# A change to a kernel

A Trainium2 kernel in Tile for eight cores. Each change is traced through the code before it is run; then its result is given, and at the end why.

## The inputs

From the reference program:

~~~python
kernel_name = 'mk_xattn_seq_d2_seqx_r4_f786ad'
~~~

The reference program's inputs, by name, type and shape, before any split over the cores:

~~~text
x: bfloat16 [16, 112, 256]
ctx_768: bfloat16 [16, 375, 192]
L0_xattn_Wq1: bfloat16 [256, 1024]
L0_xattn_Wk1: bfloat16 [256, 1024]
L0_xattn_Wv1: bfloat16 [256, 1024]
L0_xattn_Wo1: bfloat16 [1024, 256]
L0_xattn_bo1: bfloat16 [256]
L0_xattn_Wq2: bfloat16 [256, 1024]
L0_xattn_Wk2: bfloat16 [192, 1024]
L0_xattn_Wv2: bfloat16 [192, 1024]
L0_xattn_Wo2: bfloat16 [1024, 256]
L0_xattn_bo2: bfloat16 [256]
L0_xattn_Wp: bfloat16 [256, 2048]
L0_xattn_bp: bfloat16 [2048]
L0_xattn_Wf: bfloat16 [1024, 256]
L0_xattn_bf: bfloat16 [256]
L0_xattn_g1: bfloat16 [256]
L0_xattn_b1: bfloat16 [256]
L0_xattn_g2: bfloat16 [256]
L0_xattn_b2: bfloat16 [256]
L0_xattn_g3: bfloat16 [256]
L0_xattn_b3: bfloat16 [256]
L1_xattn_Wq: bfloat16 [256, 256]
L1_xattn_bq: bfloat16 [256]
L1_xattn_Wk: bfloat16 [192, 256]
L1_xattn_bk: bfloat16 [256]
L1_xattn_Wv: bfloat16 [192, 256]
L1_xattn_bv: bfloat16 [256]
L1_xattn_Wo: bfloat16 [256, 256]
L1_xattn_bo: bfloat16 [256]
L1_xattn_ln_g: bfloat16 [256]
L1_xattn_ln_b: bfloat16 [256]
L1_xattn_W1: bfloat16 [256, 1024]
L1_xattn_b1: bfloat16 [1024]
L1_xattn_W2: bfloat16 [1024, 256]
L1_xattn_b2: bfloat16 [256]
~~~

## The kernel

This version passes the check below.

~~~python
import contextlib
from concourse import bass, mybir
from concourse.masks import make_identity
BF = mybir.dt.bfloat16
F32 = mybir.dt.float32
I32 = mybir.dt.int32
AF = mybir.ActivationFunctionType
OP = mybir.AluOpType
ACT = mybir.EngineType.Activation
POOL = mybir.EngineType.Pool
PSUM = bass.MemoryType.PSUM
NB = 2
T = 112
KT = 125
NH = 16
EPS = 1e-5
LO, HI = 1e-25, 1e25
def input_shard_spec():
    ax = ("core_a", "core_b", "hbm")
    return {"x": (ax, None, None), "ctx_768": (ax, None, None)}
def weave(*lists):
    items = []
    for n, l in enumerate(lists):
        for i, f in enumerate(l):
            items.append(((i + 0.5) / len(l), n, i, f))
    for it in sorted(items, key=lambda t: t[:3]):
        it[3]()
def run(*fs):
    for f in fs:
        if isinstance(f, (list, tuple)):
            run(*f)
        else:
            f()
def kernel(tc, ins, outs):
    nc = tc.nc
    out = outs[0]
    W = lambda l, n: ins["L%d_xattn_%s" % (l, n)]
    with contextlib.ExitStack() as es:
        wp = es.enter_context(tc.sbuf_pool(name="w", bufs=1))
        kp = es.enter_context(tc.sbuf_pool(name="work", bufs=2))
        psS = es.enter_context(tc.tile_pool(name="psS", bufs=2, space=PSUM))
        psV = es.enter_context(tc.tile_pool(name="psV", bufs=2, space=PSUM))
        psM = es.enter_context(tc.tile_pool(name="psM", bufs=2, space=PSUM))
        x_bf = wp.tile([T, NB, 256], BF, name="x_bf")
        nc.sync.dma_start(out=x_bf[:], in_=ins["x"].rearrange("b t f -> t b f"))
        ctx = wp.tile([KT, NB, 3, 192], BF, name="ctx")
        nc.sync.dma_start(out=ctx[:], in_=ins["ctx_768"].rearrange("b (k p) f -> p b k f", p=KT))
        rowsA = wp.tile([8, 128], BF, name="rowsA")
        for i, n in enumerate(("g1", "b1", "g2", "b2")):
            nc.sync.dma_start(out=rowsA[2 * i:2 * i + 2, :], in_=W(0, n).rearrange("(c p) -> c p", p=128))
        def loadw(l, n):
            w = W(l, n)
            kk, m = w.shape
            if kk == 192:
                t = wp.tile([128, 2, m], BF, name="w%d%s" % (l, n))
                for f in range(2):
                    nc.sync.dma_start(out=t[:, f, :], in_=w[64 * f:64 * f + 128, :])
                return t
            t = wp.tile([128, kk // 128, m], BF, name="w%d%s" % (l, n))
            nc.sync.dma_start(out=t[:], in_=w.rearrange("(k p) m -> p k m", p=128))
            return t
        wk2 = loadw(0, "Wk2")
        wq1 = loadw(0, "Wq1")
        wk1 = loadw(0, "Wk1")
        wv1 = loadw(0, "Wv1")
        wv2 = loadw(0, "Wv2")
        wo1 = loadw(0, "Wo1")
        wq2 = loadw(0, "Wq2")
        wo2 = loadw(0, "Wo2")
        lwk = loadw(1, "Wk")
        lwv = loadw(1, "Wv")
        wpp = loadw(0, "Wp")
        wf = loadw(0, "Wf")
        lwq = loadw(1, "Wq")
        lwo = loadw(1, "Wo")
        lw1 = loadw(1, "W1")
        lw2 = loadw(1, "W2")
        mhalf = wp.tile([128, 2], F32, name="mhalf")
        nc.vector.memset(mhalf[:], -0.5)
        warm = wp.tile([128, 2], F32, name="warm")
        nc.scalar.activation(warm[:], mhalf[:], AF.Exp)
        ident = wp.tile([128, 128], BF, name="ident")
        make_identity(nc, ident[:])
        mask = wp.tile([128, 2, T], BF, name="mask")
        iot = wp.tile([128, 1], I32, name="iot")
        nc.gpsimd.iota(iot[:], pattern=[[0, 1]], base=0, channel_multiplier=1)
        def make_mask():
            modd_i = wp.tile([128, 1], I32, name="modd_i")
            nc.vector.tensor_scalar(modd_i[:], iot[:], 4, 1, OP.logical_shift_right, OP.bitwise_and)
            modd = wp.tile([128, 1], F32, name="modd")
            nc.vector.tensor_copy(modd[:], modd_i[:])
            nc.vector.memset(mask[:], 1.0)
            nc.vector.tensor_scalar(mask[:, 1, :], mask[:, 1, :], modd[:], None, OP.mult)
            nc.vector.tensor_tensor(out=mask[:, 0, :], in0=mask[:, 0, :], in1=mask[:, 1, :], op=OP.subtract)
        later = [("bp", 0, 16), ("bq", 1, 2), ("bk", 1, 2), ("b1", 1, 8), ("g3", 0, 2), ("b3", 0, 2),
                 ("ln_g", 1, 2), ("ln_b", 1, 2), ("bv", 1, 2)]
        rows = wp.tile([128, 128], BF, name="rows")
        zer = wp.tile([128, 512], BF, name="zer")
        nc.vector.memset(zer[:].bitcast(F32), 0.0)
        nc.vector.memset(rows[:].bitcast(F32), 0.0)
        col = {("g1", 0): 0, ("b1", 0): 2, ("g2", 0): 4, ("b2", 0): 6}
        r = 0
        for n, l, c in later:
            col[(n, l)] = 8 + r
            r += c
        def load_rows():
            for n, l, c in later:
                r = col[(n, l)] - 8
                nc.gpsimd.dma_start(out=rows[r:r + c, :], in_=W(l, n).rearrange("(c p) -> c p", p=128))
        nrow = r
        vcol = wp.tile([128, 8 + nrow], F32, name="vcol")
        def vc(n, l, i):
            c = col[(n, l)] + i
            return vcol[:, c:c + 1]
        def vcolA():
            pt = psM.tile([128, 8], BF, name="mm")
            nc.tensor.transpose(pt[:], rowsA[:], ident[:8, :8])
            nc.vector.tensor_copy(vcol[:, 0:8], pt[:])
        def vcolB():
            pt = psM.tile([128, 128], BF, name="mm")
            nc.tensor.transpose(pt[:], rows[:], ident[:])
            nc.vector.tensor_copy(vcol[:, 8:8 + nrow], pt[:, 0:nrow])
        def bias_mm(ps, n, l, i, cnt, cols, start):
            c = col[(n, l)] + i - 8
            nc.tensor.matmul(ps, rows[:], ident[:, c:c + cnt].unsqueeze(2).broadcast_to([128, cnt, cols]), start=start, stop=False, skip_group_check=True)
        ctxT = wp.tile([128, 2, NB, 384], BF, name="ctxT")
        nc.vector.memset(ctxT[0:64, 1, :, :].rearrange("p b s -> p (b s)").bitcast(F32), 0.0)
        nc.vector.memset(ctxT[:, 0, :, 375:384], 0.0)
        nc.vector.memset(ctxT[64:128, 1, :, 375:384], 0.0)
        k1 = [wp.tile([128, 8, 128], BF, name="k1_%d" % b) for b in range(NB)]
        PB = [wp.tile([128, 3, NH, 128], BF, name="P%d" % b) for b in range(NB)]
        Vs1 = [wp.tile([T, NH, 65], BF, name="Vs1_%d" % b) for b in range(NB)]
        Vs2 = wp.tile([KT, NB, 3, NH, 65], BF, name="Vs2")
        Vs3 = wp.tile([KT, NB, 3, NH, 17], BF, name="Vs3")
        for b in range(NB):
            nc.vector.memset(k1[b][:, :, T:128], 0.0)
            nc.vector.memset(Vs1[b][:, :, 64:65], 1.0)
        for b in range(NB):
            nc.vector.memset(PB[b][:, 0, :, T:128], 0.0)
        for b in range(NB):
            nc.vector.memset(PB[b][:, 1:3, :, T:128].rearrange("p a b c -> p (a b) c"), 0.0)
        nc.vector.memset(Vs2[:, :, :, :, 64:65].rearrange("p a k b c -> p (a k b) c"), 1.0)
        nc.vector.memset(Vs3[:, :, :, :, 16:17].rearrange("p a k b c -> p (a k b) c"), 1.0)
        bc = {}
        def bcasts():
            for l, n in ((0, "bo1"), (0, "bo2"), (0, "bf"), (1, "bo"), (1, "b2")):
                t = wp.tile([T, 256], BF, name="bc%d%s" % (l, n))
                nc.gpsimd.dma_start(out=t[:], in_=W(l, n)[:].unsqueeze(0).broadcast_to([T, 256]))
                bc[(l, n)] = t
        def evac(o, i, eng):
            if eng == "v":
                nc.vector.tensor_copy(o, i)
            else:
                nc.scalar.copy(o, i)
        def ctx_T(b, f):
            pa = psM.tile([128, 3, 128], BF, name="mm")
            for k in range(3):
                nc.tensor.transpose(pa[:, k, :KT], ctx[:, b, k, f * 64:f * 64 + 128], ident[:KT, :KT])
            lo = 64 * f
            evac(ctxT[lo:, f, b, 0:375].rearrange("p (k t) -> p k t", k=3), pa[lo:, :, :KT], "av"[f])
        K2 = wp.tile([128, 8, NB, 384], BF, name="K2")
        K3 = wp.tile([128, 2, NB, 384], BF, name="K3")
        def k_proj2(m, eng):
            ps = psS.tile([128, 2, 512], F32, name="s")
            for f in range(2):
                for b in range(NB):
                    nc.tensor.matmul(ps[:, b, 0:384], wk2[:, f, m * 128:(m + 1) * 128], ctxT[:, f, b, :], start=(f == 0), stop=(f == 1))
            evac(K2[:, m, :, :], ps[:, :, 0:384], eng)
        def k_half2(b, m):
            ps = psM.tile([128, 384], F32, name="mm")
            for f in range(2):
                nc.tensor.matmul(ps[:], wk2[:, f, m * 128:(m + 1) * 128], ctxT[:, f, b, :], start=(f == 0), stop=(f == 1))
            evac(K2[:, m, b, :], ps[:], "v")
        def k_proj3(b, m):
            ps = psM.tile([128, 384], F32, name="mm")
            bias_mm(ps[:].unsqueeze(1), "bk", 1, m, 1, 384, True)
            for f in range(2):
                nc.tensor.matmul(ps[:], lwk[:, f, m * 128:(m + 1) * 128], ctxT[:, f, b, :], start=False, stop=(f == 1), skip_group_check=True)
            evac(K3[:, m, b, :], ps[:], "a")
        def v_half2(b, k, n):
            ps = psM.tile([128, 512], F32, name="mm")
            for f in range(2):
                nc.tensor.matmul(ps[:], ctxT[:, f, b, k * KT:k * KT + 128], wv2[:, f, n * 512:(n + 1) * 512], start=(f == 0), stop=(f == 1))
            evac(Vs2[:, b, k, n * 8:n * 8 + 8, 0:64], ps[:KT, :].rearrange("p (h d) -> p h d", h=8), "v")
        def v_proj2(b, k, eng):
            ps = psS.tile([128, 2, 512], F32, name="s")
            for f in range(2):
                for n in range(2):
                    nc.tensor.matmul(ps[:, n, :], ctxT[:, f, b, k * KT:k * KT + 128], wv2[:, f, n * 512:(n + 1) * 512], start=(f == 0), stop=(f == 1))
            evac(Vs2[:, b, k, :, 0:64], ps[:KT, :, :].rearrange("p n (h d) -> p (n h) d", h=8), eng)
        def v_proj3(b, k, eng):
            ps = psM.tile([128, 256], F32, name="mm")
            for f in range(2):
                nc.tensor.matmul(ps[:], ctxT[:, f, b, k * KT:k * KT + 128], lwv[:, f, :], start=(f == 0), stop=(f == 1))
            evac(Vs3[:, b, k, :, 0:16], ps[:KT, :].rearrange("p (h d) -> p h d", h=NH), eng)
        rdens = wp.tile([T, 3, NB, NH], F32, name="rdens")
        fin = [wp.tile([T, 256], BF, name="fin%d" % b) for b in range(NB)]
        every = [wp.tile([T, 8, 256], BF, name="every%d" % b) for b in range(NB)]
        ones = wp.tile([T, 128], BF, name="ones")
        nc.vector.memset(ones[:], 1.0)
        cnt_i = wp.tile([1, 1], I32, name="cnt_i")
        def check_dens():
            rd = rdens[:].rearrange("p l b h -> p (l b h)")
            ok = wp.tile([T, 3 * NB * NH], F32, name="ok")
            okn = wp.tile([T, 1], F32, name="okn")
            okb = wp.tile([T, 1], BF, name="okb")
            nc.vector.tensor_scalar(ok[:], rd, LO, None, OP.is_ge)
            nc.vector.scalar_tensor_tensor(ok[:], rd, HI, ok[:], OP.is_le, OP.mult)
            nc.vector.tensor_reduce(out=okn[:], in_=ok[:], op=OP.add, axis=mybir.AxisListType.X)
            nc.vector.tensor_copy(okb[:], okn[:])
            pc = psM.tile([128, 1], F32, name="mm")
            nc.tensor.matmul(pc[:], ones[:], okb[:], start=True, stop=True)
            nc.vector.tensor_copy(cnt_i[:], pc[0:1, :])
        def chain(b, kp, bt, guard=False):
            S = {}
            st = {}
            def ln_norm(src):
                s6 = kp.tile([T, 6], F32, name="st" + bt)
                mv = kp.tile([T, 2], F32, name="mv" + bt)
                rs = kp.tile([T, 1], F32, name="rs" + bt)
                nc.vector.bn_stats(s6[:], src)
                nc.vector.bn_aggr(mv[:], s6[:])
                nc.vector.tensor_scalar_add(mv[:, 1:2], mv[:, 1:2], EPS)
                nc.gpsimd.tensor_tensor(out=rs[:], in0=mv[:, 1:2], in1=mhalf[:T, 0:1], op=OP.pow)
                xn = kp.tile([T, 256], BF, name="xn" + bt)
                nc.vector.tensor_scalar(xn[:], src, mv[:, 0:1], rs[:], OP.subtract, OP.mult)
                return xn
            def transp(xn, g=None, bb=None):
                pt = psM.tile([128, 2, T], BF, name="mm")
                dst = kp.tile([128, 2, T], BF, name="xT" + bt)
                for k in range(2):
                    nc.tensor.transpose(pt[:, k, :], xn[:, k * 128:(k + 1) * 128], ident[:T, :T])
                if g is None:
                    evac(dst[:], pt[:], "v")
                else:
                    for k in range(2):
                        nc.vector.tensor_scalar(dst[:, k, :], pt[:, k, :], vc(g[0], g[1], k), vc(bb[0], bb[1], k), OP.mult, OP.add)
                return dst
            def o_proj(OT, w, nk, res, dst):
                ps = psM.tile([T, 256], F32, name="mm")
                for k in range(nk):
                    st["mm"] = nc.tensor.matmul(ps[:], OT[:, k, :], w[:, k, :], start=(k == 0), stop=(k == nk - 1))
                nc.vector.tensor_tensor(out=dst, in0=ps[:], in1=res, op=OP.add)
                return ps
            def resb(src, bias, tag):
                t = kp.tile([T, 256], F32, name="rb" + tag + bt, bufs=1)
                nc.gpsimd.tensor_tensor(out=t[:], in0=src, in1=bias[:], op=OP.add)
                return t
            P = PB[b]
            def proj_step(w, dst, m, eng):
                def f():
                    ps = psM.tile([128, 4, T], F32, name="mm")
                    xT = st["xT"]
                    for j in range(4):
                        for k in range(2):
                            nc.tensor.matmul(ps[:, j, :], w[:, k, (m + j) * 128:(m + j + 1) * 128], xT[:, k, :], start=(k == 0), stop=(k == 1))
                    evac(dst()[:, m:m + 4, 0:T], ps[:], eng)
                return f
            def row_max(heads):
                mx = kp.tile([T, NH], F32, name="mx" + bt)
                for grp in heads:
                    ps = psS.tile([128, 2, 512], F32, name="s")
                    for h, j, l, r, pos in grp:
                        kw = {"tile_position": pos} if pos else {}
                        n = r.shape[1]
                        nc.tensor.matmul(ps[:T, j, 0:n], l, r, start=True, stop=True, **kw)
                    for h, j, l, r, pos in grp:
                        nc.vector.tensor_reduce(out=mx[:, h:h + 1], in_=ps[:T, j, 0:r.shape[1]], op=OP.max, axis=mybir.AxisListType.X)
                mneg = kp.tile([T, 128], BF, name="mneg" + bt)
                nc.vector.memset(mneg[:], 0.0)
                nc.vector.tensor_scalar(mneg[:, 0:NH], mx[:], -1.0, None, OP.mult)
                pt = psM.tile([128, T], BF, name="mm")
                nc.tensor.transpose(pt[:], mneg[:], ident[:T, :T])
                mT = kp.tile([128, T], BF, name="mT" + bt)
                nc.vector.tensor_copy(mT[:], pt[:])
                st["mT"] = mT
            def sub_max(o, h, stop):
                nc.tensor.matmul(o, ident[:, h:h + 1].broadcast_to([128, 128]), st["mT"][:], start=False, stop=stop, skip_group_check=True)
            def max64(kslice, nk, kt_n):
                def f():
                    kf = lambda m: K2[:, m, b, 0:KT * 3] if kt_n == 3 else k1[b][:, m, 0:T]
                    row_max([[(2 * m + j, j, st["q"][j * 64:(j + 1) * 64, m, :], kf(m)[j * 64:(j + 1) * 64, :], None) for j in range(2)]
                             for m in range(8)])
                return f
            def exp_steps(kslice, nk, kt_n):
                def step(k, hf):
                    def f():
                        qT = st["q"]
                        ps = psS.tile([128, 2, 512], F32, name="s")
                        for i in range(4):
                            m = hf * 4 + i
                            for j in range(2):
                                nc.tensor.matmul(ps[:, j, i * T:(i + 1) * T], kslice(m, k)[j * 64:(j + 1) * 64, :],
                                                 qT[j * 64:(j + 1) * 64, m, :], start=(i == 0), stop=(i == 3 and not guard), skip_group_check=True)
                        if guard:
                            for i in range(4):
                                for j in range(2):
                                    sub_max(ps[:, j, i * T:(i + 1) * T], 2 * (hf * 4 + i) + j, i == 3)
                        nc.scalar.activation(P[:nk, k, hf * 8:hf * 8 + 8, 0:T].rearrange("p (j i) q -> p j i q", j=2),
                                             ps[:nk, :, 0:4 * T].rearrange("p j (i q) -> p j i q", i=4), AF.Exp, scale=0.125)
                    return f
                return ([max64(kslice, nk, kt_n)] if guard else []) + [step(k, hf) for hf in range(2) for k in range(kt_n)]
            def pv_steps(li, nk, kt_n, V, engs):
                def mm(g):
                    def f():
                        if g == 0:
                            st["OT"] = kp.tile([128, 8, T], BF, name="OT" + bt, bufs=1)
                        pv = psV.tile([128, 4, 65], F32, name="pv")
                        for i in range(4):
                            m, j = 2 * g + i // 2, i % 2
                            slot = (m // 4) * 8 + j * 4 + m % 4
                            for k in range(kt_n):
                                nc.tensor.matmul(pv[:, i, :], P[:nk, k, slot, :], V(k, 2 * m + j), start=(k == 0), stop=(k == kt_n - 1))
                        rc = rdens[:, li, b, g * 4:g * 4 + 4]
                        nc.vector.reciprocal(rc, pv[:T, :, 64])
                        O = kp.tile([T, 4, 64], BF, name="O" + bt)
                        nc.vector.tensor_tensor(out=O[:], in0=pv[:T, :, 0:64], in1=rc.unsqueeze(2).broadcast_to([T, 4, 64]), op=OP.mult)
                        st["O%d" % g] = O
                    return f
                def tr(g):
                    def f():
                        O = st["O%d" % g]
                        pt = psM.tile([128, 2, T], BF, name="mm")
                        for i in range(2):
                            nc.tensor.transpose(pt[:, i, :], O[:, 2 * i:2 * i + 2, :].rearrange("p a d -> p (a d)"), ident[:T, :T])
                        evac(st["OT"][:, g * 2:g * 2 + 2, :], pt[:], engs[g])
                    return f
                return [mm(0), mm(1), tr(0), mm(2), tr(1), mm(3), tr(2), tr(3)]
            def ln1():
                st["xn"] = ln_norm(x_bf[:, b, :])
            def xt1():
                st["xT"] = transp(st["xn"], ("g1", 0), ("b1", 0))
                st["q"] = kp.tile([128, 8, T], BF, name="q" + bt)
            def v1(n):
                def f():
                    ps = psM.tile([T, 512], F32, name="mm")
                    for k in range(2):
                        nc.tensor.matmul(ps[:], st["xT"][:, k, :], wv1[:, k, n * 512:(n + 1) * 512], start=(k == 0), stop=(k == 1))
                    evac(Vs1[b][:, n * 8:n * 8 + 8, 0:64], ps[:].rearrange("p (h d) -> p h d", h=8), "av"[n])
                return f
            S["ln1"] = [ln1]
            S["xt1"] = [xt1]
            S["qk1"] = [proj_step(wq1, lambda: st["q"], 0, "a"), proj_step(wq1, lambda: st["q"], 4, "v"),
                        proj_step(wk1, lambda: k1[b], 0, "a"), proj_step(wk1, lambda: k1[b], 4, "v")]
            S["v1"] = [v1(0), v1(1)]
            S["exp1"] = exp_steps(lambda m, k: k1[b][:, m, :], T, 1)
            S["pv1"] = pv_steps(0, T, 1, lambda k, h: Vs1[b][:, h, :], "avav")
            def wo_1():
                st["rb"] = resb(x_bf[:, b, :], bc[(0, "bo1")], "1")
                st["x1"] = kp.tile([T, 256], F32, name="x1" + bt, bufs=1)
                o_proj(st["OT"], wo1, 8, st["rb"][:], st["x1"][:])
                st["xn"] = ln_norm(st["x1"][:])
            def ln2():
                st["rb"] = resb(st["x1"][:], bc[(0, "bo2")], "2")
                st["xT"] = transp(st["xn"], ("g2", 0), ("b2", 0))
                st["q"] = kp.tile([128, 8, T], BF, name="q" + bt)
            S["wo1"] = [wo_1, ln2]
            S["q2"] = [proj_step(wq2, lambda: st["q"], 0, "a"), proj_step(wq2, lambda: st["q"], 4, "v")]
            S["exp2"] = exp_steps(lambda m, k: K2[:, m, b, k * KT:k * KT + 128], KT, 3)
            S["pv2"] = pv_steps(1, KT, 3, lambda k, h: Vs2[:, b, k, h, :], "vvvv")
            def wo_2():
                st["x2"] = kp.tile([T, 256], F32, name="x2" + bt, bufs=1)
                o_proj(st["OT"], wo2, 8, st["rb"][:], st["x2"][:])
                st["xn"] = ln_norm(st["x2"][:])
            def ln3():
                st["rb"] = resb(st["x2"][:], bc[(0, "bf")], "3")
                st["xT"] = transp(st["xn"], ("g3", 0), ("b3", 0))
                st["hT"] = kp.tile([128, 8, T], BF, name="hT" + bt, bufs=1)
            S["wo2"] = [wo_2, ln3]
            def glu(m):
                def f():
                    ps = psS.tile([128, 2, 512], F32, name="s")
                    xT = st["xT"]
                    for j in (1, 0):
                        o = ps[:, j, 0:4 * T].rearrange("p (i t) -> p i t", i=4)
                        bias_mm(o, "bp", 0, 8 * j + m, 4, T, True)
                        for i in range(4):
                            c = (m + i + 8 * j) * 128
                            for k in range(2):
                                st["mm"] = nc.tensor.matmul(o[:, i, :], wpp[:, k, c:c + 128], xT[:, k, :], start=False, stop=(k == 1 and i == 3), skip_group_check=True)
                    gt = kp.tile([128, 4 * T], BF, name="gt" + bt)
                    nc.scalar.activation(gt[:], ps[:, 1, 0:4 * T], AF.Gelu)
                    nc.vector.tensor_tensor(out=st["hT"][:, m:m + 4, :].rearrange("p i t -> p (i t)"), in0=ps[:, 0, 0:4 * T], in1=gt[:], op=OP.mult)
                return f
            S["glu"] = [glu(0), glu(4)]
            def wff():
                st["x3"] = kp.tile([T, 256], F32, name="x3" + bt, bufs=1)
                st["xn"] = kp.tile([T, 256], BF, name="xn" + bt)
                st["ps3"] = o_proj(st["hT"], wf, 8, st["rb"][:], st["xn"][:])
            def xt3():
                ps = st["ps3"]
                st["xT"] = transp(st["xn"])
                nc.vector.tensor_tensor(out=st["x3"][:], in0=ps[:], in1=st["rb"][:], op=OP.add)
            def rb4():
                rb = resb(st["x3"][:], bc[(1, "b2")], "4")
                nc.gpsimd.tensor_tensor(out=rb[:], in0=rb[:], in1=bc[(1, "bo")][:], op=OP.add)
                st["rb"] = rb
            def q3():
                qab = kp.tile([128, 2, 2, T], BF, name="qab" + bt, bufs=1)
                ps = psM.tile([128, 2, T], F32, name="mm")
                for m in range(2):
                    for k in range(2):
                        nc.tensor.matmul(ps[:, m, :], lwq[:, k, m * 128:(m + 1) * 128], st["xT"][:, k, :], start=(k == 0), stop=(k == 1))
                for m in range(2):
                    nc.vector.scalar_tensor_tensor(qab[:, m, :, :], ps[:, m, :].unsqueeze(1).broadcast_to([128, 2, T]), vc("bq", 1, m), mask[:], OP.add, OP.mult)
                st["qab"] = qab
            S["wf"] = [wff, xt3, q3]
            S["rb4"] = [rb4]
            def exp3(k, u):
                def f():
                    ps = psS.tile([128, 2, 512], F32, name="s")
                    for m in range(2):
                        for j in range(2):
                            r = 2 * u + j
                            st["mm"] = nc.tensor.matmul(ps[:, j, m * 224:(m + 1) * 224], K3[32 * r:32 * r + 32, m, b, k * KT:k * KT + 128],
                                             st["qab"][32 * r:32 * r + 32, m, :, :].rearrange("p a t -> p (a t)"),
                                             start=(m == 0), stop=(m == 1 and not guard), skip_group_check=True, tile_position=(32 * r, 0))
                    if guard:
                        for m in range(2):
                            for a in range(2):
                                for j in range(2):
                                    sub_max(ps[:, j, m * 224 + a * T:m * 224 + (a + 1) * T], m * 8 + (2 * u + j) * 2 + a, m == 1 and a == 1)
                    nc.scalar.activation(P[:KT, k, u * 8:u * 8 + 8, 0:T].rearrange("p (j i) q -> p j i q", j=2),
                                         ps[:KT, :, 0:4 * T].rearrange("p j (i q) -> p j i q", i=4), AF.Exp, scale=0.25)
                return f
            def max3():
                row_max([[(m * 8 + r * 2 + a, r % 2, st["qab"][32 * r:32 * r + 32, m, a, :], K3[32 * r:32 * r + 32, m, b, 0:KT * 3], (32 * r, 0))
                          for r in (2 * u, 2 * u + 1)] for m in range(2) for u in range(2) for a in range(2)])
            S["exp3"] = ([max3] if guard else []) + [exp3(k, u) for u in range(2) for k in range(3)]
            def pv3(u):
                def f():
                    if u == 0:
                        st["pv"] = psV.tile([128, NH, 17], F32, name="pv")
                    for h in range(NH):
                        m, rr = divmod(h, 8)
                        r, a = divmod(rr, 2)
                        if r // 2 != u:
                            continue
                        slot = r * 4 + m * 2 + a
                        for k in range(3):
                            nc.tensor.matmul(st["pv"][:, h, :], P[:KT, k, slot, :], Vs3[:, b, k, h, :], start=(k == 0), stop=(k == 2))
                return f
            def nrm3():
                pv = st["pv"]
                rc = rdens[:, 2, b, :]
                nc.vector.reciprocal(rc, pv[:T, :, 16])
                O = kp.tile([T, NH, 16], BF, name="O3" + bt, bufs=1)
                nc.vector.tensor_tensor(out=O[:], in0=pv[:T, :, 0:16], in1=rc.unsqueeze(2).broadcast_to([T, NH, 16]), op=OP.mult)
                pt = psM.tile([128, 2, T], BF, name="mm")
                OT = kp.tile([128, 2, T], BF, name="OT3" + bt, bufs=1)
                for k in range(2):
                    nc.tensor.transpose(pt[:, k, :], O[:].rearrange("p h d -> p (h d)")[:, k * 128:(k + 1) * 128], ident[:T, :T])
                for k in range(2):
                    nc.vector.tensor_scalar(OT[:, k, :], pt[:, k, :], vc("bv", 1, k), None, OP.add)
                st["OT3"] = OT
            def wo_3():
                o4 = kp.tile([T, 256], F32, name="o4" + bt, bufs=1)
                o_proj(st["OT3"], lwo, 2, bc[(1, "bo")][:], o4[:])
                st["xn"] = ln_norm(o4[:])
            def ln4():
                st["xT"] = transp(st["xn"], ("ln_g", 1), ("ln_b", 1))
            S["pv3"] = [pv3(0), pv3(1), nrm3, wo_3, ln4]
            def ffn(h):
                def f():
                    if h == 0:
                        st["g4"] = kp.tile([128, 8, T], BF, name="g4" + bt, bufs=1)
                    ps = psM.tile([128, 4, T], F32, name="mm")
                    bias_mm(ps[:], "b1", 1, 4 * h, 4, T, True)
                    for i in range(4):
                        c = (4 * h + i) * 128
                        for k in range(2):
                            nc.tensor.matmul(ps[:, i, :], lw1[:, k, c:c + 128], st["xT"][:, k, :], start=False, stop=(k == 1 and i == 3), skip_group_check=True)
                    nc.scalar.activation(st["g4"][:, 4 * h:4 * h + 4, :], ps[:], AF.Gelu)
                return f
            def out4(h):
                def f():
                    if h == 0:
                        st["po"] = psV.tile([T, 256], F32, name="pv")
                    po = st["po"]
                    if h == 0:
                        for k in range(2):
                            nc.tensor.matmul(po[:], st["OT3"][:, k, :], lwo[:, k, :], start=(k == 0), stop=False)
                    for k in range(4 * h, 4 * h + 4):
                        nc.tensor.matmul(po[:], st["g4"][:, k, :], lw2[:, k, :], start=False, stop=(k == 7))
                    if h == 1:
                        nc.vector.tensor_tensor(out=fin[b][:], in0=po[:], in1=st["rb"][:], op=OP.add)
                return f
            S["ffn"] = [ffn(0), ffn(1), out4(0), out4(1)]
            S["st"] = st
            return S
        def after(ch):
            return tc.issue_after(ch["st"]["mm"].ins)
        A, B = chain(0, kp, "0"), chain(1, kp, "1")
        es2 = contextlib.ExitStack()
        es2.enter_context(tc.manual_schedule(engines={ACT, POOL}))
        pw = psS.tile([128, 2, 512], F32, name="s")
        for i in range(8):
            nc.tensor.matmul(pw[:, i % 2, :], zer[:, 0:128], zer[:], start=True, stop=True)
        run(A["ln1"], B["ln1"], vcolA, A["xt1"], B["xt1"], make_mask, load_rows, bcasts)
        run([lambda b=b, f=f: ctx_T(b, f) for b in range(NB) for f in range(2)])
        kk = [lambda m=m: k_proj2(m, "av"[m % 2]) for m in range(8)]
        vv = [lambda b=b, k=k: v_proj2(b, k, "a") for b in range(NB) for k in range(3)]
        k3 = [lambda b=b, m=m: k_proj3(b, m) for b in range(NB) for m in range(2)]
        v3 = [lambda b=b, k=k: v_proj3(b, k, "v") for b in range(NB) for k in range(3)]
        run(kk[0:4])
        weave(A["qk1"] + A["v1"], B["qk1"] + B["v1"], kk[4:6])
        run(A["exp1"])
        weave(B["exp1"], A["pv1"], kk[6:8])
        run(A["wo1"][0], vv[0])
        weave(B["pv1"], vv[1:3])
        run(A["wo1"][1], A["q2"], vv[3], B["wo1"][0], vv[4], A["exp2"][0], B["wo1"][1], vv[5], vcolB)
        weave(A["exp2"][1:], B["q2"])
        weave(A["pv2"], B["exp2"])
        run(A["wo2"], B["pv2"][0:6], A["glu"][0], B["pv2"][6:8], B["wo2"][0], A["glu"][1])
        with after(A):
            run(k3[0:2])
        run(B["wo2"][1], A["wf"][0])
        with after(A):
            run(k3[2:4])
        run(B["glu"], A["wf"][1:], B["wf"][0], A["exp3"][0], B["wf"][1], A["exp3"][1], B["wf"][2], A["rb4"], B["rb4"])
        run(A["exp3"][2:4])
        with after(A):
            run(v3[0:3])
        run(A["exp3"][4:6])
        with after(A):
            run(v3[3:6])
        weave(A["pv3"], B["exp3"])
        run(B["pv3"][0:3], check_dens, B["pv3"][3])
        with after(B):
            run(A["ffn"][0:2])
        es2.close()
        def tail():
            run(B["pv3"][4], B["ffn"][0], A["ffn"][2], B["ffn"][1], A["ffn"][3], B["ffn"][2:])
        good = nc.values_load(cnt_i[0:1, 0:1], min_val=0, max_val=T * 3 * NB * NH)
        with tc.If(good < T * 3 * NB * NH, preferred_fallthrough_block=False) as guard_if:
            with tc.sbuf_pool(name="redo", bufs=1) as gp:
                for b, ch in ((0, A), (1, B)):
                    G = chain(b, gp, "g", True)
                    for n in ("ln1", "xt1", "qk1", "v1", "exp1", "pv1", "wo1", "q2", "exp2", "pv2", "wo2", "glu", "wf", "exp3", "rb4"):
                        run(G[n])
                    run(G["pv3"][0:4])
                    keep = ["OT3", "rb"]
                    if b == 0:
                        run(G["pv3"][4], G["ffn"][0:2])
                        keep.append("g4")
                    else:
                        keep.append("xn")
                    for n in keep:
                        nc.vector.tensor_copy(ch["st"][n][:], G["st"][n][:])
                tail()
        with guard_if.Else():
            tail()
        with tc.collective(replica_groups=[list(range(8))], shared_outs=[e[:] for e in every], sems=NB) as cc:
            inc = [cc.remote_dma_broadcast_einops(every[b][:], fin[b][:], remote_sem=cc.sems[b], repeat="R p f -> S p R f") for b in range(NB)]
            for b in range(NB):
                cc.wait_inc(cc.sems[b], inc[b], acquire=[every[b][:]])
        for b in range(NB):
            nc.sync.dma_start(out=out.rearrange("(r b) t f -> b t r f", b=NB)[b], in_=every[b][:])
~~~

## The check

Each version is built for the chip and then run in the instruction-level simulator with its race detector on. The run must end, and the outputs must be finite and agree with the reference within bounds. A version can fail by a data race, a semaphore race, a deadlock, NaN or inf, wrong values, a read of memory that it has not written, or a refusal by the build. The simulator fills memory that was never written with NaN and refuses most reads of bytes that still belong to an earlier tile. Tile gives a tile its slot at its first write; tiles of one tag take their slots in the order in which the code first writes them, while other ready work may be reordered; a deadlock over slots is found when the kernel is built.

## Change 1, to the kernel above

~~~diff
--- before.py
+++ after.py
@@ -8,6 +8,7 @@
 OP = mybir.AluOpType
 ACT = mybir.EngineType.Activation
 POOL = mybir.EngineType.Pool
+DVE = mybir.EngineType.DVE
 PSUM = bass.MemoryType.PSUM
 NB = 2
 T = 112
@@ -214,7 +215,7 @@
         def chain(b, kp, bt, guard=False):
             S = {}
             st = {}
-            def ln_norm(src):
+            def ln_stat(src):
                 s6 = kp.tile([T, 6], F32, name="st" + bt)
                 mv = kp.tile([T, 2], F32, name="mv" + bt)
                 rs = kp.tile([T, 1], F32, name="rs" + bt)
@@ -222,9 +223,11 @@
                 nc.vector.bn_aggr(mv[:], s6[:])
                 nc.vector.tensor_scalar_add(mv[:, 1:2], mv[:, 1:2], EPS)
                 nc.gpsimd.tensor_tensor(out=rs[:], in0=mv[:, 1:2], in1=mhalf[:T, 0:1], op=OP.pow)
-                xn = kp.tile([T, 256], BF, name="xn" + bt)
-                nc.vector.tensor_scalar(xn[:], src, mv[:, 0:1], rs[:], OP.subtract, OP.mult)
-                return xn
+                st["ln"] = (src, mv, rs)
+            def ln_norm():
+                src, mv, rs = st["ln"]
+                st["xn"] = kp.tile([T, 256], BF, name="xn" + bt)
+                nc.vector.tensor_scalar(st["xn"][:], src, mv[:, 0:1], rs[:], OP.subtract, OP.mult)
             def transp(xn, g=None, bb=None):
                 pt = psM.tile([128, 2, T], BF, name="mm")
                 dst = kp.tile([128, 2, T], BF, name="xT" + bt)
@@ -290,7 +293,7 @@
                         for i in range(4):
                             m = hf * 4 + i
                             for j in range(2):
-                                nc.tensor.matmul(ps[:, j, i * T:(i + 1) * T], kslice(m, k)[j * 64:(j + 1) * 64, :],
+                                st["mm"] = nc.tensor.matmul(ps[:, j, i * T:(i + 1) * T], kslice(m, k)[j * 64:(j + 1) * 64, :],
                                                  qT[j * 64:(j + 1) * 64, m, :], start=(i == 0), stop=(i == 3 and not guard), skip_group_check=True)
                         if guard:
                             for i in range(4):
@@ -327,7 +330,8 @@
                     return f
                 return [mm(0), mm(1), tr(0), mm(2), tr(1), mm(3), tr(2), tr(3)]
             def ln1():
-                st["xn"] = ln_norm(x_bf[:, b, :])
+                ln_stat(x_bf[:, b, :])
+                ln_norm()
             def xt1():
                 st["xT"] = transp(st["xn"], ("g1", 0), ("b1", 0))
                 st["q"] = kp.tile([128, 8, T], BF, name="q" + bt)
@@ -349,24 +353,24 @@
                 st["rb"] = resb(x_bf[:, b, :], bc[(0, "bo1")], "1")
                 st["x1"] = kp.tile([T, 256], F32, name="x1" + bt, bufs=1)
                 o_proj(st["OT"], wo1, 8, st["rb"][:], st["x1"][:])
-                st["xn"] = ln_norm(st["x1"][:])
+                ln_stat(st["x1"][:])
             def ln2():
                 st["rb"] = resb(st["x1"][:], bc[(0, "bo2")], "2")
                 st["xT"] = transp(st["xn"], ("g2", 0), ("b2", 0))
                 st["q"] = kp.tile([128, 8, T], BF, name="q" + bt)
-            S["wo1"] = [wo_1, ln2]
+            S["wo1"] = [wo_1, ln_norm, ln2]
             S["q2"] = [proj_step(wq2, lambda: st["q"], 0, "a"), proj_step(wq2, lambda: st["q"], 4, "v")]
             S["exp2"] = exp_steps(lambda m, k: K2[:, m, b, k * KT:k * KT + 128], KT, 3)
             S["pv2"] = pv_steps(1, KT, 3, lambda k, h: Vs2[:, b, k, h, :], "vvvv")
             def wo_2():
                 st["x2"] = kp.tile([T, 256], F32, name="x2" + bt, bufs=1)
                 o_proj(st["OT"], wo2, 8, st["rb"][:], st["x2"][:])
-                st["xn"] = ln_norm(st["x2"][:])
+                ln_stat(st["x2"][:])
             def ln3():
                 st["rb"] = resb(st["x2"][:], bc[(0, "bf")], "3")
                 st["xT"] = transp(st["xn"], ("g3", 0), ("b3", 0))
                 st["hT"] = kp.tile([128, 8, T], BF, name="hT" + bt, bufs=1)
-            S["wo2"] = [wo_2, ln3]
+            S["wo2"] = [wo_2, ln_norm, ln3]
             def glu(m):
                 def f():
                     ps = psS.tile([128, 2, 512], F32, name="s")
@@ -390,6 +394,8 @@
             def xt3():
                 ps = st["ps3"]
                 st["xT"] = transp(st["xn"])
+            def x3f():
+                ps = st["ps3"]
                 nc.vector.tensor_tensor(out=st["x3"][:], in0=ps[:], in1=st["rb"][:], op=OP.add)
             def rb4():
                 rb = resb(st["x3"][:], bc[(1, "b2")], "4")
@@ -404,7 +410,7 @@
                 for m in range(2):
                     nc.vector.scalar_tensor_tensor(qab[:, m, :, :], ps[:, m, :].unsqueeze(1).broadcast_to([128, 2, T]), vc("bq", 1, m), mask[:], OP.add, OP.mult)
                 st["qab"] = qab
-            S["wf"] = [wff, xt3, q3]
+            S["wf"] = [wff, xt3, q3, x3f]
             S["rb4"] = [rb4]
             def exp3(k, u):
                 def f():
@@ -456,10 +462,10 @@
             def wo_3():
                 o4 = kp.tile([T, 256], F32, name="o4" + bt, bufs=1)
                 o_proj(st["OT3"], lwo, 2, bc[(1, "bo")][:], o4[:])
-                st["xn"] = ln_norm(o4[:])
+                ln_stat(o4[:])
             def ln4():
                 st["xT"] = transp(st["xn"], ("ln_g", 1), ("ln_b", 1))
-            S["pv3"] = [pv3(0), pv3(1), nrm3, wo_3, ln4]
+            S["pv3"] = [pv3(0), pv3(1), nrm3, wo_3, ln_norm, ln4]
             def ffn(h):
                 def f():
                     if h == 0:
@@ -499,7 +505,7 @@
         run(A["ln1"], B["ln1"], vcolA, A["xt1"], B["xt1"], make_mask, load_rows, bcasts)
         run([lambda b=b, f=f: ctx_T(b, f) for b in range(NB) for f in range(2)])
         kk = [lambda m=m: k_proj2(m, "av"[m % 2]) for m in range(8)]
-        vv = [lambda b=b, k=k: v_proj2(b, k, "a") for b in range(NB) for k in range(3)]
+        vv = [lambda b=b, k=k: v_proj2(b, k, "a" if 3 * b + k < 2 else "v") for b in range(NB) for k in range(3)]
         k3 = [lambda b=b, m=m: k_proj3(b, m) for b in range(NB) for m in range(2)]
         v3 = [lambda b=b, k=k: v_proj3(b, k, "v") for b in range(NB) for k in range(3)]
         run(kk[0:4])
@@ -507,17 +513,26 @@
         run(A["exp1"])
         weave(B["exp1"], A["pv1"], kk[6:8])
         run(A["wo1"][0], vv[0])
-        weave(B["pv1"], vv[1:3])
-        run(A["wo1"][1], A["q2"], vv[3], B["wo1"][0], vv[4], A["exp2"][0], B["wo1"][1], vv[5], vcolB)
-        weave(A["exp2"][1:], B["q2"])
+        run(B["pv1"][0:4], vv[1], A["wo1"][1:3], B["pv1"][4:8], A["q2"], A["exp2"][0], B["wo1"][0])
+        with after(A):
+            run(vv[2])
+        run(A["exp2"][1], B["wo1"][1:3])
+        with after(A):
+            run(vv[3])
+        run(A["exp2"][2], vcolB, B["q2"], A["exp2"][3])
+        with after(A):
+            run(vv[4])
+        run(A["exp2"][4])
+        with after(A):
+            run(vv[5])
+        run(A["exp2"][5])
         weave(A["pv2"], B["exp2"])
-        run(A["wo2"], B["pv2"][0:6], A["glu"][0], B["pv2"][6:8], B["wo2"][0], A["glu"][1])
-        with after(A):
-            run(k3[0:2])
-        run(B["wo2"][1], A["wf"][0])
-        with after(A):
-            run(k3[2:4])
-        run(B["glu"], A["wf"][1:], B["wf"][0], A["exp3"][0], B["wf"][1], A["exp3"][1], B["wf"][2], A["rb4"], B["rb4"])
+        with tc.manual_schedule(engines={DVE}):
+            run(A["wo2"][0], B["pv2"][0:3], A["wo2"][1], B["pv2"][3:5], A["wo2"][2], B["pv2"][5:8], A["glu"][0], B["wo2"][0], A["glu"][1])
+            with after(A):
+                run(k3)
+            run(B["wo2"][1:3], A["wf"][0:2], B["glu"][0], A["wf"][2], B["glu"][1])
+            run(A["exp3"][0], B["wf"][0:2], A["exp3"][1], B["wf"][2], A["wf"][3], B["wf"][3], A["rb4"], B["rb4"])
         run(A["exp3"][2:4])
         with after(A):
             run(v3[0:3])
@@ -528,9 +543,10 @@
         run(B["pv3"][0:3], check_dens, B["pv3"][3])
         with after(B):
             run(A["ffn"][0:2])
+        run(B["pv3"][4])
         es2.close()
         def tail():
-            run(B["pv3"][4], B["ffn"][0], A["ffn"][2], B["ffn"][1], A["ffn"][3], B["ffn"][2:])
+            run(B["pv3"][5], B["ffn"][0], A["ffn"][2], B["ffn"][1], A["ffn"][3], B["ffn"][2:])
         good = nc.values_load(cnt_i[0:1, 0:1], min_val=0, max_val=T * 3 * NB * NH)
         with tc.If(good < T * 3 * NB * NH, preferred_fallthrough_block=False) as guard_if:
             with tc.sbuf_pool(name="redo", bufs=1) as gp:
@@ -538,10 +554,10 @@
                     G = chain(b, gp, "g", True)
                     for n in ("ln1", "xt1", "qk1", "v1", "exp1", "pv1", "wo1", "q2", "exp2", "pv2", "wo2", "glu", "wf", "exp3", "rb4"):
                         run(G[n])
-                    run(G["pv3"][0:4])
+                    run(G["pv3"][0:5])
                     keep = ["OT3", "rb"]
                     if b == 0:
-                        run(G["pv3"][4], G["ffn"][0:2])
+                        run(G["pv3"][5], G["ffn"][0:2])
                         keep.append("g4")
                     else:
                         keep.append("xn")
~~~

### Trace

1. The diff in order.
 - `DVE` names a fifth engine constant.
 - `ln_norm(src)` splits into `ln_stat(src)`, which writes `s6`, `mv`, `rs` and leaves `st["ln"]`, and `ln_norm()`, which writes `st["xn"]`.
 - `exp_steps` stores its score matmul in `st["mm"]`.
 - `ln1`, `wo_1`, `wo_2`, `wo_3` call the halves; `S["wo1"]`, `S["wo2"]` have 3 entries, and `S["pv3"]` has 6.
 - `xt3` loses the read of `ps3` that fills `x3`; the new `x3f` holds it, and `S["wf"] = [wff, xt3, q3, x3f]`.
 - `vv[2..5]` evacuate by DVE; `vv[0..1]` by ACT.
 - The middle order is rewritten: `vv[2..5]` sit behind `after(A)`, and a block from `A["wo2"][0]` to `B["rb4"]` runs under `tc.manual_schedule(engines={DVE})`.
 - `B["pv3"][4]` moves before `es2.close()`; the tail and the guard use the new indices.

2. Is every `st["ln"]` and `st["xn"]` written before its read? Chain A calls `ln_stat` in `wo_1`, and `A["wo1"][1:3]` is `ln_norm, ln2`, so `xn` is ready for `transp`. B has `B["wo1"][0]`, later `B["wo1"][1:3]`. For the second block, `A["wo2"][0]`, `[1]`, `[2]` and `B["wo2"][0]`, `[1:3]` follow the same order. `st` belongs to one chain, so A and B do not overwrite each other's triple. The names resolve.

3. New index of `pv3`: `B["pv3"][0:3]` gives `pv3(0), pv3(1), nrm3`; `[3]` is `wo_3`, `[4]` is `ln_norm`, and the tail's `[5]` is `ln4`. In the guard, `G["pv3"][0:5]` ends with `ln_norm`, so `keep.append("xn")` copies a written tile. `ln4` is run for b == 0 through `[5]`. These indices are consistent.

4. `after(A)` before `vv[2]` reads `st["mm"]`. The last A matmul stored is now from `A["exp2"][0]`, because `exp_steps` assigns it. `vv[2]` takes a psS slot after that score tile in code order, so the edge points the same way as the slot order. All of `vv[0..2]` (b = 0) precede `weave(A["pv2"], B["exp2"])`, and `vv[3..5]` precede B's `pv2`, so `Vs2` is written before use. The DVE evacuation reads PSUM and writes SBUF, which VectorE may do.

5. PSUM space: psS is 2 slots of 4096 B (4 banks), psV 2 banks, psM 2 banks, 8 in all. The Trainium skill's PSUM page gives 8 banks of 2 KiB per partition, so there is no third psM slot available. The pool is declared `bufs=2`, and every tile there is named "mm".

6. The moved read in `x3f` lengthens the life of `ps3`. Before the change `xt3` issued `transp(st["xn"])` and then at once the add that read `ps`. Now the tile made by `wff` stays live until `S["wf"][3]`. How many psM tiles are needed at once in the new order?

 Walk the "mm" tiles from `A["wf"][0]`, calling the slots X and Y. The four `k3` tiles are evacuated by ACT, and B's `ln3` transpose by DVE, so both slots come free.
 - `A["wf"][0]`: `o_proj` writes ps3_A, slot X. DVE reads it for `xn`, but `x3f` of A will also read it, so X stays held.
 - `A["wf"][1]`: `transp` writes its `pt` in Y; `evac(dst[:], pt[:], "v")` frees Y.
 - `B["glu"][0]`: psS only.
 - `A["wf"][2]`: `q3` writes `ps` in Y; the two `scalar_tensor_tensor` on DVE free Y.
 - `B["glu"][1]`, `A["exp3"][0]`: psS only.
 - `B["wf"][0]`: `o_proj` writes ps3_B in Y. X still holds ps3_A, and Y is now held until `x3f` of B.
 - `B["wf"][1]`: `xt3` calls `transp`, whose `pt = psM.tile(...)` needs a slot for its first write by `nc.tensor.transpose`. X and Y are both held.

7. Can X be released to let that `pt` in? The remaining reader of ps3_A is `nc.vector.tensor_tensor(out=st["x3"][:], in0=ps[:], in1=st["rb"][:], op=OP.add)` in A's `x3f`. The order is `run(A["exp3"][0], B["wf"][0:2], A["exp3"][1], B["wf"][2], A["wf"][3], B["wf"][3], ...)`. A's `x3f` thus comes after B's `xt3` and after B's `q3`.

 Data dependence alone would let it run early: it needs ps3_A and the `rb` of `ln3`, both there. But the block is under `tc.manual_schedule(engines={DVE})`, so the DVE instructions keep the written order. Ahead of A's `x3f` stand the `evac` of B's `pt`, which is `evac(dst[:], pt[:], "v")`, and B's two `qab` instructions.

8. The cycle, then: B's transpose waits for slot X; X waits for A's `x3f`; A's `x3f` waits on the DVE order behind the evacuation of B's `pt`; that evacuation waits for B's transpose. No other tile can give a slot: Y is ps3_B, whose `x3f` is later still. Swapping X and Y changes nothing.

 Could a tile be released before its last traced reader? Releases depend on all accessors of a tile, so `x3f` counts. Could `pt` go elsewhere? `transp` names only `psM`, tag "mm".

9. Did the earlier version have this wait? There `xt3` read ps3 right behind its own transpose, so X was free before B's `wff`. At most two "mm" tiles were live, so the cycle comes from the move of the read together with the DVE order.

10. The guard chain runs `G["wf"]` in sequence for one batch: ps3 in X, `pt` then `q3`'s tile in Y, then `x3f`. Two slots suffice there. In the main block, the earlier DVE part (`A["wo2"]`, `B["pv2"]`) holds each psM tile only up to its own add or evacuation, and psV's `pv` is read within `mm(g)`, so it advances.

11. Weighing: indices, new names and the DVE evacuations hold. The slot cycle at B's `xt3` uses three simultaneously live "mm" tiles against two slots, and the fixed DVE order makes it certain, not schedule-dependent. It would be met when the schedule is built, before any value is computed. The one thing not printed is the inside of `manual_schedule`; its name and use indicate written order on the named engines. The forecast is a deadlock found at build.

Verdict before the run: it deadlocks (chance of passing: 5 in 100).

### Result

The version deadlocked.

~~~text
concourse.bass_interp.DeadlockException: Deadlock detected!
Tile mm_1211 (needed by I-1213, InstMatmult from kernel.py::235) is waiting for a slot of tag 'mm' (without tag= or offset=, a tile's tag is its name) of pool 'psM' (bufs=2); all of that tag's slots are held by mm_1126, mm_1201.
If the tiles on a line above must be live at the same time, raise bufs= for their tag or give some of them another tag.
Core 0, ins I-1214, InstMatmult from kernel.py::235 deadlocked waiting for instruction I-1213, InstMatmult from kernel.py::235 to start in instruction I-1214
Core 0, ins I-1215, InstTensorCopy from kernel.py::153 deadlocked waiting for instruction I-1214, InstMatmult from kernel.py::235 to complete in instruction I-1215
Core 0, ins I-1215, InstTensorCopy from kernel.py::153 deadlocked waiting for instruction I-1213, InstMatmult from kernel.py::235 to complete in instruction I-1215
Core 0, ins I-1224, InstMatmult from kernel.py::409 deadlocked waiting for instruction I-1215, InstTensorCopy from kernel.py::153 to complete in instruction I-1224
Core 0, ins I-1224, InstMatmult from kernel.py::409 deadlocked waiting for instruction I-1213, InstMatmult from kernel.py::235 to start in instruction I-1224
Core 0, ins I-1225, InstMatmult from kernel.py::409 deadlocked waiting for instruction I-1215, InstTensorCopy from kernel.py::153 to complete in instruction I-1225
Core 0, ins I-1225, InstMatmult from kernel.py::409 deadlocked waiting for instruction I-1224, InstMatmult from kernel.py::409 to start in instruction I-1225
Core 0, ins I-1225, InstMatmult from kernel.py::409 deadlocked waiting for instruction I-1213, InstMatmult from kernel.py::235 to start in instruction I-1225
Core 0, ins I-1226, InstMatmult from kernel.py::409 deadlocked waiting for instruction I-1213, Ins
~~~

## Trying a fix

Step 8 found it. mm_1211, wanted by transpose I-1213 (line 235), is B's pt; holders mm_1126 and mm_1201 are likely ps3 of A and of B. I-1215 (line 153) is pt's evacuation, ahead of A's x3f in DVE order. A's x3f must precede B's xt3.

~~~diff
--- before.py
+++ after.py
@@ -533,5 +533,5 @@
                 run(k3)
             run(B["wo2"][1:3], A["wf"][0:2], B["glu"][0], A["wf"][2], B["glu"][1])
-            run(A["exp3"][0], B["wf"][0:2], A["exp3"][1], B["wf"][2], A["wf"][3], B["wf"][3], A["rb4"], B["rb4"])
+            run(A["exp3"][0], B["wf"][0], A["wf"][3], B["wf"][1], A["exp3"][1], B["wf"][2], B["wf"][3], A["rb4"], B["rb4"])
         run(A["exp3"][2:4])
         with after(A):
~~~

When B's transpose needs a slot, A's x3f stands ahead of its evacuation on DVE and needs only ps3_A and rb, so X comes free. B's pt and q3 tile then pass through X while ps3_B holds Y: two live tiles for two slots. Both x3f calls still precede rb4, which replaces st["rb"]. No tile is added. The remaining risk is a later fault that the build stop hid, in the guard or at the new after(A) edges; none shows in the order. Chance of passing: 88 in 100.

The patched version passed the check.

The run confirms that the written order with `A["wf"][3]` between `B["wf"][0]` and `B["wf"][1]` passes. The guard chain was built with it, but the result does not show whether the simulator ran that arm; the patched version was not run on a chip. The patch cures the fault for the check. It gives up part of the change's order: B's transpose evacuation and `qab` instructions now stand behind A's `x3f` on DVE. B's `x3f` keeps its place after `q3`.

## Why change 1 failed

A tile keeps its slot until all its accessors are done, traced readers included, and a fixed engine order can put the last of them behind work that needs that slot. Here B's `pt` (mm_1211) waits for a slot while A's `ps3` (mm_1126) and B's `ps3` (mm_1201) hold both, and A's `x3f` stands behind the evacuation of `pt` on DVE. The numbers bear the names out: counting tiles and instructions back from I-1213 in the written order, B's `ps3` comes at 1201 and A's at 1126. Before the change no `tc.manual_schedule` fixed the DVE order, and `xt3` issued the last read of `ps3` itself.

On a chip. The build stops while the instructions are being ordered, so no program exists and nothing reaches a chip.

The trace in hindsight. Steps 6 to 8 decided it: the walk of the two slots and the DVE order reach the pair that the message reports.

One false detail: step 1 says "`DVE` names a fifth engine constant"; the printed code has `ACT` and `POOL`, so `DVE` is the third.

Step 11 names the unprinted inside of `manual_schedule`, so step 7's fixed DVE order rested on a reading of its name; the deadlock fits that reading. The patched version keeps the lines checked in steps 2 to 4 and passes.

To carry over. When a change moves the last read of a tile later while an engine's order is fixed, count the live tiles of that tag at each first write until the read, across all interleaved chains, and compare the count with `bufs`. Where the count is larger, see whether an access that would free a slot can still run before the work that waits for the slot; if none can, the order deadlocks.
